# A change to a kernel

A Trainium2 kernel in Tile for eight cores. Each change is traced through the code before it is run; then its result is given, and at the end why.

## The inputs

From the reference program:

~~~python
kernel_name = 'mk_xattn_ffn_d1_seqx_r4_6728f7'
~~~

The reference program's inputs, by name, type and shape, before any split over the cores:

~~~text
x: bfloat16 [4, 1024, 256]
ctx_1024: bfloat16 [4, 64, 256]
L0_xattn_Wq: bfloat16 [256, 256]
L0_xattn_bq: bfloat16 [256]
L0_xattn_Wk: bfloat16 [256, 256]
L0_xattn_bk: bfloat16 [256]
L0_xattn_Wv: bfloat16 [256, 256]
L0_xattn_bv: bfloat16 [256]
L0_ffn_gate_w: bfloat16 [256, 8]
L0_ffn_w1: bfloat16 [8, 256, 1024]
L0_ffn_w2: bfloat16 [8, 1024, 256]
~~~

## The kernel

This version passes the check below. Lines that stand in the diff are not repeated here, as marked.

~~~python
import concourse.bass as bass
from concourse import mybir
from concourse.libnrt import PhysicalAddress, get_dma_mask_from_physical, logical_to_physical_core_id
from concourse.masks import make_identity, make_upper_triangular
BF = mybir.dt.bfloat16
F32 = mybir.dt.float32
U32 = mybir.dt.uint32
# ... lines 8 to 14 stand in the diff
    return {
        "x": (batch, "hbm", None),
        "ctx_1024": (batch, None, None),
        "L0_ffn_w1": ("hbm", None, None),
        "L0_ffn_w2": ("hbm", None, None),
    }
def phys_of(arm, rank):
    return logical_to_physical_core_id(arm.logical - arm.logical % 8 + rank, arm.node_id_4 & 1, trn_type="TRN2")
def send(cc, arm, rank, src, dst, sem):
    ph = phys_of(arm, rank)
    pa = PhysicalAddress.from_phys(ph)
    mask = get_dma_mask_from_physical(arm.pa.phys, ph)
    return bass.RemoteDMATransfer(
        dma_engine_mask=mask, src=src, dst=bass.Dst(dst, rid=pa.rid, pnc=pa.pnc, write_sem=sem.sem)
    )
def engines_between(arm, a, b):
    return bin(get_dma_mask_from_physical(phys_of(arm, a), phys_of(arm, b))).count("1")
def kernel(tc, ins, outs):
    nc = tc.nc
    V, S, G, PE = nc.vector, nc.scalar, nc.gpsimd, nc.tensor
    out = outs[0]
    with (
        tc.sbuf_pool(name="sb", bufs=1) as sb,
        tc.sbuf_pool(name="rot", bufs=2) as rot,
        tc.psum_pool(name="ps", bufs=1) as ps,
        tc.tile_pool(name="dram", bufs=1, space=bass.MemoryType.DRAM) as dram,
    ):
        def wbank(shape, dtype=F32, name="w"):
            return ps.tile(shape, dtype, name=name, tag="w", bufs=5)
        S.preload_act_table_set("natural_log_exp_and_others")
        xs = sb.tile([128, 4, 256], BF, name="xs")
        wk = sb.tile([128, 2, 256], BF, name="wk")
        wq = sb.tile([128, 2, 256], BF, name="wq")
        wv = sb.tile([128, 2, 256], BF, name="wv")
        ctx = sb.tile([64, 256], BF, name="ctx")
        gw = sb.tile([128, 2, 8], BF, name="gw")
        brow = sb.tile([1, 2, 256], BF, name="brow")
# ... lines 52 to 88 stand in the diff
        V.memset(wide[:], 1.0)
        ones = wide[:, 0:128]
        par = nc.vector.partition_id() % 2
        sel = sb.tile([128, 2], F32, name="sel")
        V.memset(sel[:, 0:1], 0.0)
        V.memset(sel[:, 1:2], 1.0)
        epst = sb.tile([128, 1], F32, name="epst")
        V.memset(epst[:], EPS)
        mean_w = sb.tile([128, 128], BF, name="mean_w")
        V.memset(mean_w[:], 1.0 / 256)
        hcol = sb.tile([128, 2], F32, name="hcol")
        V.tensor_copy(out=hcol[:, 1:2], in_=sel[:, bass.ds(par, 1)])
# ... lines 101 to 130 stand in the diff
            for k in range(2):
                PE.matmul(p[:], lhsT=wk[:, k, 128 * m : 128 * m + 128], rhs=wq[:, k], start=k == 0, stop=k == 1)
            S.copy(out=gT[:, m], in_=p[:])
        ctxT = sb.tile([128, 2, 64], BF, name="ctxT")
        p = wbank([128, 2, 64], BF, "p_ctxT")
# ... lines 136 to 148 stand in the diff
        p = wbank([128, 2], name="p_b")
        for i in range(2):
# ... lines 151 to 177 stand in the diff
            for k in range(2):
                PE.matmul(p[:, m : m + 1], lhsT=wk[:, k, 128 * m : 128 * m + 128], rhs=bq[k], start=k == 0, stop=k == 1)
        for k in range(2):
            PE.matmul(p[:, 2:10], lhsT=mean_w[:], rhs=grel[:, k], start=k == 0, stop=k == 1)
# ... lines 182 to 192 stand in the diff
        sm = sb.tile([128, 4], F32, name="sm")
        rs = sb.tile([128, 4], F32, name="rs")
        wn = sb.tile([128, 4, 64], BF, name="wn")
        a8 = sb.tile([128, 4, 8], F32, name="a8")
        for hf in range(2):
            s = wbank([128, 2, 72], name=f"sc{hf}")
            for i in range(2):
                j = 2 * hf + i
                for k in range(2):
                    PE.matmul(s[:, i], lhsT=xT[:, k, 128 * j : 128 * j + 128], rhs=mext[:, k], start=k == 0, stop=False)
                PE.matmul(s[:, i], lhsT=ones[0:1, :], rhs=rrow[:], start=False, stop=True)
# ... lines 204 to 211 stand in the diff
        p = wbank([128, 2, 8], name="p_h")
        for m in range(2):
            for k in range(2):
                PE.matmul(p[:, m], lhsT=wv[:, k, 128 * m : 128 * m + 128], rhs=mext[:, k, 64:72], start=k == 0, stop=k == 1)
        V.tensor_copy(out=wvT[:, :, 256:264], in_=p[:])
        p = wbank([128, 2], name="p_b")
        for i in range(2):
# ... lines 219 to 227 stand in the diff
            PE.matmul(p[:], lhsT=ctxT[:, k], rhs=wvT[:, k], start=k == 0, stop=False, skip_group_check=True)
# ... lines 229 to 243 stand in the diff
            p = wbank([64, 256], BF, "p_wT")
            for i in range(2):
                PE.transpose(p[:, 128 * i : 128 * i + 128], wn[:, 2 * hf + i], ident[:])
            S.copy(out=wT[:, 256 * hf : 256 * hf + 256], in_=p[:])
        for hf in range(2):
            js = slice(2 * hf, 2 * hf + 2)
            V.tensor_mul(out=a8[:, js], in0=sc[hf][:, :, 64:72], in1=std[:, js].unsqueeze(2).to_broadcast([128, 2, 8]))
        b8 = wbank([128, 4, 8], name="b8")
        for hf in range(2):
            for i in range(2):
                j = 2 * hf + i
                PE.matmul(x1[hf][:, i], lhsT=wT[:, 128 * j : 128 * j + 128], rhs=vext[:, 0:256], start=False, stop=True, skip_group_check=True)
            for i in range(2):
                j = 2 * hf + i
# ... lines 258 to 265 stand in the diff
        xo = sb.tile([128, 4, 256], BF, name="xo")
# ... lines 267 to 298 stand in the diff
        al = [sb.tile([128, 8, 256], BF, name=f"al{i}") for i in range(4)]
        shared = [pkO[:], xo[:]] + [t[:] for t in rp] + [t[:, 1:8] for t in al]
        with tc.collective(replica_groups=[list(range(8))], shared_outs=shared, sems=11) as cc:
            for arm in tc.SwitchCoreId([mybir.EngineType.Pool], n=256):
                r = arm.logical % 8
                cc.remote_dma_fused([send(cc, arm, r ^ 1, pk[:, 1], pkO[:], cc.sems[0])])
                cc.wait_inc(cc.sems[0], 16, acquire=[pkO[:]])
                cc.remote_dma_fused([send(cc, arm, r ^ 1, xm[:], xo[:], cc.sems[1])])
                cc.wait_inc(cc.sems[1], 16, acquire=[xo[:]])
            xD = dram.tile([1024, 256], BF, name="xD")
# ... lines 309 to 342 stand in the diff
            cs = sb.tile([128, ROUNDS], F32, name="cs")
            gb = sb.tile([128, ROUNDS], BF, name="gb")
            tcs = sb.tile([128, ROUNDS], F32, name="tcs")
            bmask = block[:].rearrange("p (e j) -> p e j", e=4)[:, :, 0]
            for r in range(ROUNDS):
                c = slice(r, r + 1)
                V.tensor_scalar(out=junk[:], in0=keys[0][:], scalar1=thr[:, c], scalar2=None, op0=ALU.is_ge, op1=ALU.add, accum_out=cd[:, c])
                S.activation(out=junk2[:], in_=keys[1][:], func=ACT.Sign, scale=-1.0, bias=thr[:, c], accum_out=cs[:, c])
                V.tensor_scalar(out=gb[:, c], in0=cs[:, c], scalar1=0.5, scalar2=cd[:, c], op0=ALU.mult, op1=ALU.is_le)
# ... lines 352 to 357 stand in the diff
                    V.tensor_add(out=tcs[:, c], in0=thr[:, c], in1=cst[:, c])
                    V.scalar_tensor_tensor(out=thr[:, r + 1 : r + 2], in0=jj[:, 0:1], scalar=steps[r], in1=tcs[:, c], op0=ALU.mult, op1=ALU.add)
# ... lines 360 to 385 stand in the diff
                mm(pp[:, 1], ones, rep(hs[:, 0, h], 8))
            mm(pp[:, 1, 4:8], hones[:, 0], rep(hs[:, 1, 0], 4))
            mm(pp[:, 1, 0:4], hones[:, 1], rep(hs[:, 1, 1], 4), stop=True)
            warm(ae[:, 1, 0, 0:1].to_broadcast([128, 128]), 3)
            pos = sb.tile([128, 8, 4], F32, name="pos")
            pos2 = sb.tile([128, 2, 8, 4], F32, name="pos2")
# ... lines 392 to 411 stand in the diff
            ys = [sb.tile([128, 2, 256], BF, name=f"ys{e}") for e in range(4)]
            xgs = [sb.tile([128, 2, 256], BF, name=f"xgs{e}") for e in range(4)]
            pt = [sb.tile([128, 8, 256], BF, name=f"pt{e}") for e in range(4)]
# ... lines 415 to 439 stand in the diff
                            out=xr[e][:, c], out_offset=None, in_=xD[:],
                            in_offset=bass.IndirectOffsetOnAxis(ap=rows[e][:, c : c + 1], axis=0),
                        )
                V.tensor_copy(out=tps[e][:], in_=tp[:, :, 0:1])
            def put_rows(e):
                for c in range(2):
                    G.indirect_dma_start(
                        out=zD[:], out_offset=bass.IndirectOffsetOnAxis(ap=rows[e][:, c : c + 1], axis=0),
                        in_=ys[e][:, c], in_offset=None, compute_op=ALU.add,
                    )
            def gather_transpose(e):
                p = wbank([128, 2, 256], BF, "xgT")
                for c in range(2):
                    for k in range(2):
                        PE.transpose(p[:, k, 128 * c : 128 * c + 128], xr[e][:, c, 128 * k : 128 * k + 128], ident[:])
                V.tensor_copy(out=xgs[e][:], in_=p[:])
            def ffn1(e):
                for q in range(4):
                    hp = wbank([128, 2, 256], name="hp")
                    for m in range(2):
                        hc = 2 * q + m
# ... lines 461 to 468 stand in the diff
                    V.tensor_scalar(out=ys[e][:, c], in0=yp[:], scalar1=tps[e][:, c], scalar2=None, op0=ALU.mult)
            def scatter_rows(e):
                for c in range(2):
                    V.tensor_scalar(out=sct[e - 2][:, c], in0=posr[:, e - 2], scalar1=lcol[:, c : c + 1], scalar2=None, op0=ALU.is_equal)
            obank = [None, None]
            def back(e, dst, tile_, start=False, stop=False):
                for c in range(2):
                    PE.matmul(
                        dst, lhsT=sct[e - 2][:, c, 128 * tile_ : 128 * tile_ + 128], rhs=ys[e][:, c],
                        start=start and c == 0, stop=stop and c == 1, skip_group_check=True,
                    )
# ... lines 480 to 488 stand in the diff
            slot_columns(0)
            ffn2(0)
            gather_transpose(1)
            ffn1(1)
            one_hot(3, V)
            slot_columns(3)
            put_rows(0)
            scatter_rows(2)
            scatter_rows(3)
            gather_transpose(2)
            ffn2(1)
            put_rows(1)
            for h in (1, 0):
                nc.sync.dma_start(out=z[h][:], in_=zD[512 * h : 512 * h + 512].rearrange("(j p) c -> p j c", p=128))
            ffn1(2)
            gather_transpose(3)
            ffn2(2)
            ffn1(3)
            for hf in range(2):
                obank[hf] = wbank([128, 2, 256], name=f"o{hf}")
                for i in range(2):
# ... lines 510 to 522 stand in the diff
                back(3, O(i), 4 + i, stop=True)
                S.copy(out=po[i][:], in_=O(i))
                for arm in tc.SwitchCoreId([mybir.EngineType.Pool], n=256):
                    r = arm.logical % 8
                    cc.remote_dma_fused([send(cc, arm, r ^ 1, po[i][:], rp[i][:], cc.sems[2 + i])], local_sem=cc.sems[10])
                    cc.wait_inc(cc.sems[2 + i], 16, acquire=[rp[i][:]])
            def to_first(i):
                back(3, M(i), i, stop=True)
                V.tensor_add(out=al[i][:, 0], in0=M(i), in1=rp[i][:])
                for arm in tc.SwitchCoreId([mybir.EngineType.Pool], n=256):
                    r = arm.logical % 8
                    n = sum(engines_between(arm, q, 0) for q in range(1, 8))
                    if r:
                        cc.remote_dma_fused([send(cc, arm, 0, al[i][:, 0], al[i][:, r], cc.sems[6 + i])], local_sem=cc.sems[10])
                    else:
                        cc.wait_inc(cc.sems[6 + i], n, acquire=[al[i][:, 1:8]])
            to_peer(0)
            to_peer(2)
            to_first(0)
            to_peer(1)
            to_first(2)
            to_peer(3)
            to_first(1)
            to_first(3)
            for arm in tc.SwitchCoreId([mybir.EngineType.Pool], n=256):
                r = arm.logical % 8
                n = 4 * engines_between(arm, r, r ^ 1)
                if r:
                    n += 4 * engines_between(arm, r, 0)
                cc.wait_inc(cc.sems[10], n, acquire_for_writing=[t[:] for t in po + al], block_collective=True)
            ov = out.rearrange("b s c -> (b s) c").rearrange("(r j p) c -> j p r c", r=8, p=128)
            pid_a = nc.scalar.partition_id()
            nc.scalar.dma_start(out=ov[2], in_=al[2][:], cond=pid_a < 1, cond_hint=True)
            nc.scalar.dma_start(out=ov[3], in_=al[3][:], cond=pid_a < 1, cond_hint=True)
            ordered.__exit__(None, None, None)
            pid_s = nc.sync.partition_id()
            nc.sync.dma_start(out=ov[0], in_=al[0][:], cond=pid_s < 1, cond_hint=True)
            nc.sync.dma_start(out=ov[1], in_=al[1][:], cond=pid_s < 1, cond_hint=True)
~~~

## The check

Each version is built for the chip and then run in the instruction-level simulator with its race detector on. The run must end, and the outputs must be finite and agree with the reference within bounds. A version can fail by a data race, a semaphore race, a deadlock, NaN or inf, wrong values, a read of memory that it has not written, or a refusal by the build. The simulator fills memory that was never written with NaN and refuses most reads of bytes that still belong to an earlier tile. Tile gives a tile its slot at its first write; tiles of one tag take their slots in the order in which the code first writes them, while other ready work may be reordered; a deadlock over slots is found when the kernel is built. The race detector takes semaphore waits and drains, with what follows from them, as order. Queue order serves between TensorE's matmuls and transposes, except in the row-tile case below; on another engine it does not order a compute instruction's write after an earlier compute instruction's read, whatever the distance. It also counts as data races, when nothing orders them, two engines on one PSUM bank and 32-partition quadrant, reads included; two matmuls from different row tiles of one tiling mode into one bank and quadrant; and two Pool instructions in which different Q7 cores both read or both write the same 16 partitions, the cores being counted from each operand's start partition. A wait on an engine's compute instruction covers its earlier compute instructions. Most reads of SBUF or PSUM bytes last written under another tensor's name are refused, padding included.

## Change 1, to the kernel above

~~~diff
--- before.py
+++ after.py
@@ -8,7 +8,7 @@
 ALU = mybir.AluOpType
 ACT = mybir.ActivationFunctionType
 X = mybir.AxisListType.X
-ROUNDS = 4
+ROUNDS = 3
 EPS = 1e-5
 def input_shard_spec():
     batch = ("core_a", "core_b")
@@ -52,37 +52,21 @@
         xv = ins["x"][0].rearrange("(j p) c -> p j c", p=128)
         halves = lambda name: ins[name].rearrange("(k p) d -> p k d", p=128)
         nc.sync.dma_start(out=xs[:, 0:2], in_=xv[:, 0:2])
+        nc.sync.dma_start(out=xs[:, 2:4], in_=xv[:, 2:4])
         nc.sync.dma_start(out=wk[:], in_=halves("L0_xattn_Wk"))
         nc.sync.dma_start(out=wq[:], in_=halves("L0_xattn_Wq"))
-        nc.sync.dma_start(out=xs[:, 2:4], in_=xv[:, 2:4])
         nc.sync.dma_start(out=ctx[:], in_=ins["ctx_1024"][0])
         nc.sync.dma_start(out=wv[:], in_=halves("L0_xattn_Wv"))
+        nc.sync.dma_start(out=brow[:, 1, :], in_=ins["L0_xattn_bv"][:].unsqueeze(0))
+        nc.gpsimd.dma_start(out=gw[:], in_=halves("L0_ffn_gate_w"))
         nc.gpsimd.dma_start(out=brow[:, 0, :], in_=ins["L0_xattn_bq"][:].unsqueeze(0))
-        nc.gpsimd.dma_start(out=gw[:], in_=halves("L0_ffn_gate_w"))
         ident = sb.tile([128, 128], BF, name="ident")
         make_identity(nc, ident[:])
-        nc.gpsimd.dma_start(out=brow[:, 1, :], in_=ins["L0_xattn_bv"][:].unsqueeze(0))
         w1 = [sb.tile([128, 2, 1024], BF, name=f"w1_{e}") for e in range(4)]
         w2 = [sb.tile([128, 8, 256], BF, name=f"w2_{e}") for e in range(4)]
         for e in range(4):
             nc.sync.dma_start(out=w1[e][:], in_=ins["L0_ffn_w1"][e].rearrange("(k p) h -> p k h", p=128))
             nc.sync.dma_start(out=w2[e][:], in_=ins["L0_ffn_w2"][e].rearrange("(k p) c -> p k c", p=128))
-        upper = sb.tile([128, 128], BF, name="upper")
-        make_upper_triangular(nc, upper[:], diag=False)
-        iota = sb.tile([128, 256], BF, name="iota")
-        G.iota(iota[:], [[1, 256]], base=-256, channel_multiplier=0, allow_small_or_imprecise_dtypes=True)
-        lcol = sb.tile([128, 2], F32, name="lcol")
-        G.iota(lcol[:], [[128, 2]], base=-256, channel_multiplier=1, allow_small_or_imprecise_dtypes=True)
-        off = sb.tile([128, 1], F32, name="off")
-        for g in range(4):
-            G.iota(off[32 * g : 32 * g + 32], [[0, 1]], base=0, channel_multiplier=1, allow_small_or_imprecise_dtypes=True)
-        cols = sb.tile([128, 8, 4, 3], BF, name="cols")
-        G.iota(cols[:, :, :, 1], [[128, 8], [0, 4]], base=0, channel_multiplier=0, allow_small_or_imprecise_dtypes=True)
-        G.iota(cols[:, :, :, 2], [[0, 8], [0, 4]], base=0, channel_multiplier=1, allow_small_or_imprecise_dtypes=True)
-        zero = sb.tile([128, 2048], BF, name="zero")
-        G.memset(zero[:], 0.0)
-        zD = dram.tile([1024, 256], BF, name="zD")
-        nc.sync.dma_start(out=zD[:].rearrange("(p j) c -> p (j c)", p=128), in_=zero[:])
         ordered = tc.manual_schedule(engines={mybir.EngineType.PE, mybir.EngineType.Activation, mybir.EngineType.DVE})
         ordered.__enter__()
         wide = sb.tile([128, 512], BF, name="wide")
@@ -101,30 +85,47 @@
         rrow = sb.tile([1, 72], BF, name="rrow")
         V.memset(rrow[:], 0.0)
         V.tensor_scalar(out=hcol[:, 0:1], in0=hcol[:, 1:2], scalar1=-1.0, scalar2=1.0, op0=ALU.mult, op1=ALU.add)
+        block = sb.tile([128, 128], BF, name="block")
+        lo4 = sb.tile([128, 4], F32, name="lo4")
+        hones = sb.tile([128, 2, 128], BF, name="hones")
+        steps = [32.0 ** -(r + 1) for r in range(ROUNDS)]
+        V.memset(lo4[:], -sum(steps))
+        V.memset(block[:], 0.0)
+        for g in range(4):
+            V.memset(block[32 * g : 32 * g + 32, 32 * g : 32 * g + 32], 1.0)
+        for i in range(2):
+            V.tensor_scalar(out=hones[:, i], in0=ones, scalar1=hcol[:, i : i + 1], scalar2=None, op0=ALU.mult)
         heat = ps.tile([128, 512], F32, name="heat", bufs=1)
         def warm(lhsT, n):
             for _ in range(n):
                 PE.matmul(heat[:], lhsT=lhsT, rhs=wide[:], start=True, stop=True)
-        warm(ones, 5)
+        warm(ones, 7)
         st = sb.tile([128, 4, 6], F32, name="st")
         mv = sb.tile([128, 4, 2], F32, name="mv")
         lnv = sb.tile([128, 4], F32, name="lnv")
         rstd = sb.tile([128, 4], F32, name="rstd")
         std = sb.tile([128, 4], F32, name="std")
         xn = sb.tile([128, 4, 256], BF, name="xn")
-        def stats(hf):
-            for j in (2 * hf, 2 * hf + 1):
-                V.bn_stats(out=st[:, j], in_=xs[:, j])
-            for j in (2 * hf, 2 * hf + 1):
-                V.bn_aggr(out=mv[:, j], in_=st[:, j])
+        stat = lambda j: V.bn_stats(out=st[:, j], in_=xs[:, j])
+        aggr = lambda j: V.bn_aggr(out=mv[:, j], in_=st[:, j])
         def rstds(hf):
             js = slice(2 * hf, 2 * hf + 2)
             S.activation(out=lnv[:, js], in_=mv[:, js, 1], func=ACT.Ln, bias=epst[:])
             S.activation(out=rstd[:, js], in_=lnv[:, js], func=ACT.Exp, scale=-0.5)
         def norm(j):
             V.tensor_scalar(out=xn[:, j], in0=xs[:, j], scalar1=mv[:, j, 0:1], scalar2=rstd[:, j : j + 1], op0=ALU.subtract, op1=ALU.mult)
-        stats(0)
+        stat(0)
+        stat(1)
+        stat(2)
+        aggr(0)
+        aggr(1)
+        stat(3)
         rstds(0)
+        aggr(2)
+        aggr(3)
+        norm(0)
+        norm(1)
+        rstds(1)
         gT = sb.tile([128, 2, 256], BF, name="gT")
         for m in range(2):
             p = wbank([128, 256], name="p_gT")
@@ -136,13 +137,26 @@
         for k in range(2):
             PE.transpose(p[:, k], ctx[:, 128 * k : 128 * k + 128], ident[0:64, 0:64])
         S.copy(out=ctxT[:], in_=p[:])
-        stats(1)
-        rstds(1)
+        upper = sb.tile([128, 128], BF, name="upper")
+        make_upper_triangular(nc, upper[:], diag=False)
+        iota = sb.tile([128, 256], BF, name="iota")
+        G.iota(iota[:], [[1, 256]], base=-256, channel_multiplier=0, allow_small_or_imprecise_dtypes=True)
+        lcol = sb.tile([128, 2], F32, name="lcol")
+        G.iota(lcol[:], [[128, 2]], base=-256, channel_multiplier=1, allow_small_or_imprecise_dtypes=True)
+        off = sb.tile([128, 1], F32, name="off")
+        for g in range(4):
+            G.iota(off[32 * g : 32 * g + 32], [[0, 1]], base=0, channel_multiplier=1, allow_small_or_imprecise_dtypes=True)
+        cols = sb.tile([128, 8, 4, 3], BF, name="cols")
+        G.iota(cols[:, :, :, 1], [[128, 8], [0, 4]], base=0, channel_multiplier=0, allow_small_or_imprecise_dtypes=True)
+        G.iota(cols[:, :, :, 2], [[0, 8], [0, 4]], base=0, channel_multiplier=1, allow_small_or_imprecise_dtypes=True)
+        zero = sb.tile([128, 2048], BF, name="zero")
+        G.memset(zero[:], 0.0)
+        zD = dram.tile([1024, 256], BF, name="zD")
+        nc.sync.dma_start(out=zD[:].rearrange("(p j) c -> p (j c)", p=128), in_=zero[:])
         grel = sb.tile([128, 2, 8], BF, name="grel")
         gdif = sb.tile([128, 2, 4], F32, name="gdif")
-        norm(0)
         V.tensor_sub(out=gdif[:], in0=gw[:, :, 4:8], in1=gw[:, :, 0:4])
-        norm(1)
+        norm(2)
         V.scalar_tensor_tensor(out=grel[:, :, 0:4], in0=gdif[:], scalar=hcol[:, 1:2], in1=gw[:, :, 0:4], op0=ALU.mult, op1=ALU.add)
         V.scalar_tensor_tensor(out=grel[:, :, 4:8], in0=gdif[:], scalar=hcol[:, 0:1], in1=gw[:, :, 0:4], op0=ALU.mult, op1=ALU.add)
         bcol = sb.tile([128, 4], BF, name="bcol")
@@ -151,27 +165,21 @@
             PE.matmul(p[:, i : i + 1], lhsT=brow[:, 0, 128 * i : 128 * i + 128], rhs=ones[0:1, 0:1], start=True, stop=True)
         V.tensor_copy(out=bcol[:, 0:2], in_=p[:])
         bq, bv = [[bcol[:, 2 * i + k : 2 * i + k + 1] for k in range(2)] for i in range(2)]
-        norm(2)
         norm(3)
+        xT = sb.tile([128, 2, 512], BF, name="xT")
+        def xpose(hf):
+            p = wbank([128, 2, 256], BF, "p_xT")
+            for j in (2 * hf, 2 * hf + 1):
+                for k in range(2):
+                    PE.transpose(p[:, k, 128 * (j % 2) : 128 * (j % 2) + 128], xn[:, j, 128 * k : 128 * k + 128], ident[:])
+            S.copy(out=xT[:, :, 256 * hf : 256 * hf + 256], in_=p[:])
+        xpose(0)
         mext = sb.tile([128, 2, 72], BF, name="mext")
         p = wbank([128, 2, 64], name="p_m")
         for m in range(2):
             for k in range(2):
                 PE.matmul(p[:, m], lhsT=gT[:, k, 128 * m : 128 * m + 128], rhs=ctxT[:, k], start=k == 0, stop=k == 1)
         S.copy(out=mext[:, :, 0:64], in_=p[:])
-        wvT = sb.tile([128, 2, 264], BF, name="wvT")
-        p_wvT = wbank([128, 2, 256], BF, "p_wvT")
-        for k in range(2):
-            for m in range(2):
-                PE.transpose(p_wvT[:, m, 128 * k : 128 * k + 128], wv[:, k, 128 * m : 128 * m + 128], ident[:])
-        xT = sb.tile([128, 2, 512], BF, name="xT")
-        p_xT = [wbank([128, 2, 256], BF, "p_xT") for _ in range(2)]
-        def xpose(hf):
-            for j in (2 * hf, 2 * hf + 1):
-                for k in range(2):
-                    PE.transpose(p_xT[hf][:, k, 128 * (j % 2) : 128 * (j % 2) + 128], xn[:, j, 128 * k : 128 * k + 128], ident[:])
-        xpose(0)
-        S.copy(out=xT[:, :, 0:256], in_=p_xT[0][:])
         u = sb.tile([128, 2], BF, name="u")
         p = wbank([128, 10], name="p_u")
         for m in range(2):
@@ -182,11 +190,17 @@
         V.tensor_copy(out=u[:], in_=p[:, 0:2])
         V.tensor_sub(out=mext[:, :, 64:72], in0=grel[:], in1=p[:, 2:10].unsqueeze(1).to_broadcast([128, 2, 8]))
         xpose(1)
-        V.tensor_copy(out=xT[:, :, 256:512], in_=p_xT[1][:])
         p = wbank([1, 64], name="p_r")
         for k in range(2):
             PE.matmul(p[:], lhsT=u[:, k : k + 1], rhs=ctxT[:, k], start=k == 0, stop=k == 1)
         S.copy(out=rrow[:, 0:64], in_=p[:])
+        wvT = sb.tile([128, 2, 264], BF, name="wvT")
+        p_wvT = wbank([128, 2, 256], BF, "p_wvT")
+        for k in range(2):
+            for m in range(2):
+                PE.transpose(p_wvT[:, m, 128 * k : 128 * k + 128], wv[:, k, 128 * m : 128 * m + 128], ident[:])
+        V.tensor_copy(out=wvT[:, :, 0:256], in_=p_wvT[:])
+        warm(ident[:], 2)
         sc = []
         nmx = sb.tile([128, 4], F32, name="nmx")
         ex = sb.tile([128, 4, 64], BF, name="ex")
@@ -204,8 +218,6 @@
             sc.append(s)
             js = slice(2 * hf, 2 * hf + 2)
             V.reduce_max(out=nmx[:, js], in_=s[:, :, 0:64], axis=X, negate=True)
-            if hf == 0:
-                V.tensor_copy(out=wvT[:, :, 0:256], in_=p_wvT[:])
             for i in range(2):
                 j = 2 * hf + i
                 S.activation(out=ex[:, j], in_=s[:, i, 0:64], func=ACT.Exp, bias=nmx[:, j : j + 1], accum_out=sm[:, j : j + 1])
@@ -219,9 +231,6 @@
             PE.matmul(p[:, i : i + 1], lhsT=brow[:, 1, 128 * i : 128 * i + 128], rhs=ones[0:1, 0:1], start=True, stop=True)
         V.tensor_copy(out=bcol[:, 2:4], in_=p[:])
         x1 = [ps.tile([128, 2, 256], F32, name=f"x1_{hf}", bufs=1) for hf in range(2)]
-        for hf in range(2):
-            for i in range(2):
-                PE.matmul(x1[hf][:, i], lhsT=ident[:], rhs=xs[:, 2 * hf + i], start=i == 0, stop=False, skip_group_check=True)
         vext = sb.tile([64, 264], BF, name="vext")
         p = wbank([64, 264], name="p_v")
         for k in range(2):
@@ -229,15 +238,23 @@
         PE.matmul(p[:, 0:256], lhsT=ones[0:1, 0:64], rhs=brow[:, 1], start=False, stop=False, skip_group_check=True)
         for k in range(2):
             PE.matmul(p[:, 256:264], lhsT=bv[k].to_broadcast([128, 64]), rhs=mext[:, k, 64:72], start=False, stop=k == 1, skip_group_check=True)
+        S.copy(out=vext[:], in_=p[:])
         wT = sb.tile([64, 512], BF, name="wT")
+        for hf in range(2):
+            for i in range(2):
+                PE.matmul(x1[hf][:, i], lhsT=ident[:], rhs=xs[:, 2 * hf + i], start=i == 0, stop=False, skip_group_check=True)
         def soften(hf):
             js = slice(2 * hf, 2 * hf + 2)
             V.reciprocal(out=rs[:, js], in_=sm[:, js])
             V.tensor_mul(out=wn[:, js], in0=ex[:, js], in1=rs[:, js].unsqueeze(2).to_broadcast([128, 2, 64]))
         soften(0)
-        V.tensor_copy(out=vext[:], in_=p[:])
         soften(1)
         S.activation(out=std[:], in_=lnv[:], func=ACT.Exp, scale=0.5)
+        thr = sb.tile([128, ROUNDS], F32, name="thr")
+        cst = sb.tile([128, ROUNDS], F32, name="cst")
+        V.tensor_scalar(out=thr[:, 0:1], in0=off[:], scalar1=steps[0], scalar2=None, op0=ALU.mult)
+        for r in range(ROUNDS - 1):
+            V.tensor_scalar(out=cst[:, r : r + 1], in0=off[:], scalar1=steps[r + 1] - steps[r], scalar2=-steps[r], op0=ALU.mult, op1=ALU.add)
         st1 = sb.tile([128, 4, 6], F32, name="st1")
         mv1 = sb.tile([128, 4, 2], F32, name="mv1")
         for hf in range(2):
@@ -258,8 +275,9 @@
                 PE.matmul(b8[:, j], lhsT=wT[:, 128 * j : 128 * j + 128], rhs=vext[:, 256:264], start=True, stop=True)
             for i in range(2):
                 V.bn_stats(out=st1[:, 2 * hf + i], in_=x1[hf][:, i])
-        warm(ident[:], 6)
+        warm(ident[:], 9)
         lnv1 = sb.tile([128, 4], F32, name="lnv1")
+        lns = sb.tile([128, 4], F32, name="lns")
         rstd1 = sb.tile([128, 4], F32, name="rstd1")
         nmr1 = sb.tile([128, 4], F32, name="nmr1")
         xm = sb.tile([128, 4, 256], BF, name="xm")
@@ -267,32 +285,41 @@
         lg = sb.tile([128, 4, 8], F32, name="lg")
         lg2 = sb.tile([128, 4, 8], F32, name="lg2")
         lge = sb.tile([128, 4, 8], F32, name="lge")
+        root = sb.tile([128, 4, 8], F32, name="root")
         gmx = sb.tile([128, 4], F32, name="gmx")
-        prob = sb.tile([128, 4, 8], F32, name="prob")
+        key = sb.tile([128, 4, 8], F32, name="key")
+        gsum = sb.tile([128, 4], F32, name="gsum")
+        scale = sb.tile([128, 4], F32, name="scale")
         bc = lambda t: t.unsqueeze(2).to_broadcast([128, 4, 8])
+        V.tensor_add(out=lg[:], in0=b8[:], in1=a8[:])
         for j in range(4):
             V.bn_aggr(out=mv1[:, j], in_=st1[:, j])
+        V.reduce_max(out=gmx[:], in_=lg[:], axis=X)
         S.activation(out=lnv1[:], in_=mv1[:, :, 1], func=ACT.Ln, bias=epst[:])
         S.activation(out=rstd1[:], in_=lnv1[:], func=ACT.Exp, scale=-0.5)
-        V.tensor_add(out=lg[:], in0=b8[:], in1=a8[:])
-        V.reduce_max(out=gmx[:], in_=lg[:], axis=X)
         V.tensor_sub(out=lg2[:], in0=lg[:], in1=bc(gmx[:]))
         V.tensor_mul(out=lg[:], in0=lg2[:], in1=bc(rstd1[:]))
+        V.scalar_tensor_tensor(out=nmr1[:], in0=mv1[:, :, 0], scalar=-1.0, in1=rstd1[:], op0=ALU.mult, op1=ALU.mult)
         S.activation(out=lge[:], in_=lg[:], func=ACT.Exp)
-        V.scalar_tensor_tensor(out=nmr1[:], in0=mv1[:, :, 0], scalar=-1.0, in1=rstd1[:], op0=ALU.mult, op1=ALU.mult)
-        gsum = sb.tile([128, 4], F32, name="gsum")
+        S.activation(out=root[:], in_=lg[:], func=ACT.Exp, scale=0.25)
         V.reduce_sum(out=gsum[:], in_=lge[:], axis=X)
-        V.reciprocal(out=gmx[:], in_=gsum[:])
+        S.activation(out=lns[:], in_=gsum[:], func=ACT.Ln)
+        S.activation(out=scale[:], in_=lns[:], func=ACT.Exp, scale=-0.25)
         pk = sb.tile([128, 2, 2, 4, 4], BF, name="pk")
         pkO = sb.tile([128, 2, 4, 4], BF, name="pkO")
-        rb = gmx[:].unsqueeze(2).to_broadcast([128, 4, 4])
+        rb = scale[:].unsqueeze(2).to_broadcast([128, 4, 4])
+        V.tensor_mul(out=pk[:, 1, 0], in0=root[:, :, 4:8], in1=rb)
+        V.tensor_mul(out=key[:], in0=root[:], in1=bc(scale[:]))
+        V.tensor_mul(out=pk[:, 0, 0], in0=root[:, :, 0:4], in1=rb)
         for i in (1, 0):
-            es = slice(4 * i, 4 * i + 4)
-            V.tensor_mul(out=pk[:, i, 0], in0=lge[:, :, es], in1=rb)
-            V.tensor_mul(out=prob[:, :, es], in0=lge[:, :, es], in1=rb)
-        for i in (1, 0):
-            V.tensor_sub(out=pk[:, i, 1], in0=prob[:, :, 4 * i : 4 * i + 4], in1=pk[:, i, 0])
-        for j in range(4):
+            V.tensor_sub(out=pk[:, i, 1], in0=key[:, :, 4 * i : 4 * i + 4], in1=pk[:, i, 0])
+        pb = [[sb.tile([128, 4, 128], BF, name=f"pb{h}{s}") for s in range(2)] for h in range(2)]
+        spread = lambda h, s: pb[h][s][:].rearrange("p j (e q) -> p j e q", e=4)
+        wide_of = lambda t: t.unsqueeze(3).to_broadcast([128, 4, 4, 32])
+        for s in range(2):
+            V.tensor_copy(out=spread(0, s), in_=wide_of(pk[:, 0, s]))
+        V.tensor_scalar(out=xm[:, 3], in0=x1[1][:, 1], scalar1=rstd1[:, 3:4], scalar2=nmr1[:, 3:4], op0=ALU.mult, op1=ALU.add)
+        for j in range(3):
             S.activation(out=xm[:, j], in_=x1[j // 2][:, j % 2], func=ACT.Identity, bias=nmr1[:, j : j + 1], scale=rstd1[:, j : j + 1])
         po = [sb.tile([128, 256], BF, name=f"po{i}") for i in range(4)]
         rp = [sb.tile([128, 256], BF, name=f"rp{i}") for i in range(4)]
@@ -309,34 +336,21 @@
             xDv = xD[:].rearrange("(j p) c -> p j c", p=128)
             nc.sync.dma_start(out=xDv[:, 0:4], in_=xm[:])
             nc.sync.dma_start(out=xDv[:, 4:8], in_=xo[:])
-            block = sb.tile([128, 128], BF, name="block")
-            steps = [32.0 ** -(r + 1) for r in range(ROUNDS)]
-            thr = sb.tile([128, ROUNDS], F32, name="thr")
-            cst = sb.tile([128, ROUNDS], F32, name="cst")
-            lo4 = sb.tile([128, 4], F32, name="lo4")
-            hones = sb.tile([128, 2, 128], BF, name="hones")
-            V.memset(lo4[:], -sum(steps))
-            V.memset(block[:], 0.0)
-            for g in range(4):
-                V.memset(block[32 * g : 32 * g + 32, 32 * g : 32 * g + 32], 1.0)
-            for i in range(2):
-                V.tensor_scalar(out=hones[:, i], in0=ones, scalar1=hcol[:, i : i + 1], scalar2=None, op0=ALU.mult)
-            V.tensor_scalar(out=thr[:, 0:1], in0=off[:], scalar1=steps[0], scalar2=None, op0=ALU.mult)
-            for r in range(ROUNDS - 1):
-                V.tensor_scalar(out=cst[:, r : r + 1], in0=off[:], scalar1=steps[r + 1] - steps[r], scalar2=-steps[r], op0=ALU.mult, op1=ALU.add)
             pks = [pk[:, 0], pkO[:]]
             ptile = lambda s, j: pks[j // 4][:, s, j % 4]
-            pb = [[sb.tile([128, 4, 128], BF, name=f"pb{h}{s}") for s in range(2)] for h in range(2)]
             kt = sb.tile([128, 8, 4], F32, name="kt")
+            kt2 = sb.tile([128, 8, 4], F32, name="kt2")
+            kq = sb.tile([128, 2, 8, 4], F32, name="kq")
+            bc8 = lambda t: t.unsqueeze(1).to_broadcast([128, 8, 4])
             keys = [wbank([128, 512], name=f"keys{h}") for h in range(2)]
             for h in range(2):
+                for s in range(2) if h else ():
+                    (S.copy if s else V.tensor_copy)(out=spread(h, s), in_=wide_of(pkO[:, s]))
                 for s in range(2):
-                    V.tensor_copy(
-                        out=pb[h][s][:].rearrange("p j (e q) -> p j e q", e=4),
-                        in_=pks[h][:, s].unsqueeze(3).to_broadcast([128, 4, 4, 32]),
-                    )
                     for j in range(4):
                         PE.matmul(keys[h][:, 128 * j : 128 * j + 128], lhsT=pb[h][s][:, j], rhs=ident[:], start=s == 0 and j == 0, stop=s == 1, skip_group_check=True)
+                if h == 0:
+                    warm(ident[:], 4)
             junk = sb.tile([128, 512], BF, name="junk")
             junk2 = sb.tile([128, 512], BF, name="junk2")
             cd = sb.tile([128, ROUNDS], F32, name="cd")
@@ -352,6 +366,11 @@
                 if r == 0:
                     for h in range(2):
                         V.tensor_add(out=kt[:, 4 * h : 4 * h + 4], in0=pks[h][:, 0], in1=pks[h][:, 1])
+                if r + 1 == ROUNDS:
+                    S.preload_act_table_set("gelu_and_others")
+                    V.tensor_sub(out=kt2[:], in0=kt[:], in1=bc8(lo4[:]))
+                    V.tensor_scalar(out=kq[:, 1], in0=kt2[:], scalar1=1.0 / steps[-1], scalar2=None, op0=ALU.mult)
+                    V.tensor_scalar(out=kq[:, 0], in0=kt2[:], scalar1=1.0 / steps[-1], scalar2=-1.0, op0=ALU.mult, op1=ALU.add)
                 jj = wbank([128, 5], name="jj")
                 if r + 1 < ROUNDS:
                     PE.matmul(jj[:, 0:1], lhsT=block[:], rhs=gb[:, c], start=True, stop=True)
@@ -360,26 +379,24 @@
                 jl = wbank([128, 4], name="jl")
                 PE.matmul(jl[:], lhsT=gb[:, c].to_broadcast([128, 128]), rhs=bmask, start=True, stop=True)
                 warm(gb[:, c].to_broadcast([128, 128]), 3)
-                V.scalar_tensor_tensor(out=lo4[:], in0=jl[:], scalar=steps[r], in1=lo4[:], op0=ALU.mult, op1=ALU.add)
-            hi4 = sb.tile([128, 4], F32, name="hi4")
-            V.tensor_scalar(out=hi4[:], in0=lo4[:], scalar1=steps[-1], scalar2=None, op0=ALU.add)
+                if r + 1 < ROUNDS:
+                    V.scalar_tensor_tensor(out=lo4[:], in0=jl[:], scalar=steps[r], in1=lo4[:], op0=ALU.mult, op1=ALU.add)
             ae = sb.tile([128, 2, 8, 4], BF, name="ae")
             ge = sb.tile([128, 8, 4], BF, name="ge")
-            bc8 = lambda t: t.unsqueeze(1).to_broadcast([128, 8, 4])
-            V.tensor_tensor(out=ae[:, 0], in0=kt[:], in1=bc8(hi4[:]), op=ALU.is_gt)
-            V.tensor_tensor(out=ge[:], in0=kt[:], in1=bc8(lo4[:]), op=ALU.is_ge)
-            V.tensor_sub(out=ae[:, 1], in0=ge[:], in1=ae[:, 0])
+            V.tensor_tensor(out=ae[:, 0], in0=kq[:, 0], in1=bc8(jl[:]), op=ALU.is_gt)
+            V.tensor_tensor(out=ge[:], in0=kq[:, 1], in1=bc8(jl[:]), op=ALU.is_ge)
             hs = sb.tile([128, 2, 2, 4], BF, name="hs")
             with nc.allow_low_precision(reason="counts of at most four"):
                 for a in range(2):
                     V.reduce_sum(out=hs[:, a], in_=ae[:, a].rearrange("p (h j) e -> p h e j", h=2), axis=X)
+                    if a == 0:
+                        V.tensor_sub(out=ae[:, 1], in0=ge[:], in1=ae[:, 0])
             pp = wbank([128, 2, 8, 4], name="pp")
             mm = lambda o, l, r_, start=False, stop=False: PE.matmul(o, lhsT=l, rhs=r_, start=start, stop=stop, skip_group_check=True)
             mm(pp[:], upper[:], ae[:], start=True)
             for h in range(2):
                 for i in range(3):
-                    for a in range(2):
-                        mm(pp[:, a, 4 * h + i + 1 : 4 * h + 4], ones, ae[:, a, 4 * h + i : 4 * h + i + 1].to_broadcast([128, 3 - i, 4]))
+                    mm(pp[:, :, 4 * h + i + 1 : 4 * h + 4], ones, ae[:, :, 4 * h + i : 4 * h + i + 1].to_broadcast([128, 2, 3 - i, 4]))
             rep = lambda t, n: t.unsqueeze(1).to_broadcast([128, n, 4])
             mm(pp[:, 0, 4:8], ones, rep(hs[:, 0, 0], 4))
             for h in range(2):
@@ -392,20 +409,6 @@
             posb = sb.tile([128, 4, 8], BF, name="posb")
             V.scalar_tensor_tensor(out=pos2[:], in0=pp[:], scalar=-256.0, in1=ae[:], op0=ALU.add, op1=ALU.mult)
             V.tensor_add(out=pos[:], in0=pos2[:, 0], in1=pos2[:, 1])
-            V.tensor_copy(out=posb[:], in_=pos[:].rearrange("p j e -> p e j"))
-            p = wbank([32, 128], BF, "p_pos")
-            PE.transpose(p[:], posb[:].rearrange("p e j -> p (e j)"), ident[:])
-            posT = sb.tile([32, 128], BF, name="posT")
-            S.copy(out=posT[:], in_=p[:])
-            posD = dram.tile([32, 128], BF, name="posD")
-            posr = sb.tile([128, 2, 1024], BF, name="posr")
-            nc.sync.dma_start(out=posD[:], in_=posT[:])
-            nc.sync.dma_start(out=posr[:], in_=posD[16:32].rearrange("(o a) b -> o (a b)", o=1).to_broadcast([128, 2048]))
-            ordered.__exit__(None, None, None)
-            ordered = tc.manual_schedule(engines={mybir.EngineType.PE})
-            ordered.__enter__()
-            for h in range(2):
-                V.tensor_copy(out=cols[:, 4 * h : 4 * h + 4, :, 0], in_=pks[h][:, 0])
             sct = [sb.tile([128, 2, 1024], BF, name=f"sct{e}") for e in range(2)]
             rows = [sb.tile([128, 2], U32, name=f"rows{e}") for e in range(4)]
             z = [sb.tile([128, 4, 256], BF, name=f"z{h}") for h in range(2)]
@@ -415,25 +418,23 @@
             xr = [sb.tile([128, 2, 256], BF, name=f"xr{e}") for e in range(4)]
             hT = [sb.tile([128, 8, 256], BF, name=f"hT{e}") for e in range(4)]
             tps = [sb.tile([128, 2, 1], F32, name=f"tps{e}") for e in range(4)]
-            def one_hot(e, eng):
-                for j in range(8):
+            def one_hot(e, eng, tiles=range(8)):
+                for j in tiles:
                     eng.tensor_scalar(out=pt[e][:, j], in0=iota[:], scalar1=pos[:, j, e : e + 1], scalar2=None, op0=ALU.is_equal)
-            def gather_matmul(e):
+            def gather_matmul(e, tiles):
                 xg = [wbank([128, 256], name="xg") for _ in range(2)]
-                for j in range(8):
+                for j in tiles:
                     for k in range(2):
                         src = (xm if j < 4 else xo)[:, j % 4, 128 * k : 128 * k + 128]
                         PE.matmul(xg[k][:], lhsT=src, rhs=pt[e][:, j], start=j == 0, stop=j == 7)
-                for k in range(2):
-                    (S.copy if k else V.tensor_copy)(out=xgs[e][:, k], in_=xg[k][:])
+                return xg
             def slot_columns(e):
                 tp = wbank([128, 2, 3], name="tp")
                 for c in range(2):
                     for j in range(8):
                         PE.matmul(tp[:, c], lhsT=pt[e][:, j, 128 * c : 128 * c + 128], rhs=cols[:, j, e], start=j == 0, stop=j == 7)
-                tmp = rot.tile([128, 2], F32, name="tmp")
-                V.tensor_copy(out=tmp[:], in_=tp[:, :, 1])
-                V.tensor_add(out=rows[e][:], in0=tmp[:], in1=tp[:, :, 2])
+                with nc.allow_low_precision(reason="row numbers below 1024"):
+                    V.reduce_sum(out=rows[e][:], in_=tp[:, :, 1:3], axis=X)
                 if e:
                     for c in range(2):
                         G.indirect_dma_start(
@@ -461,8 +462,13 @@
                         for k in range(2):
                             PE.matmul(hp[:, m], lhsT=w1[e][:, k, 128 * hc : 128 * hc + 128], rhs=xgs[e][:, k], start=k == 0, stop=k == 1)
                     S.activation(out=hT[e][:, 2 * q : 2 * q + 2], in_=hp[:], func=ACT.Gelu)
-            def ffn2(e):
+            def O_rest():
+                for i in (0, 2, 1, 3):
+                    PE.matmul(O(i), lhsT=ident[:], rhs=z[1][:, i], start=False, stop=False, skip_group_check=True)
+            def ffn2(e, between=None):
                 for c in range(2):
+                    if c and between:
+                        between()
                     yp = wbank([128, 256], name="yp")
                     for hc in range(8):
                         PE.matmul(yp[:], lhsT=hT[e][:, hc, 128 * c : 128 * c + 128], rhs=w2[e][:, hc], start=hc == 0, stop=hc == 7)
@@ -480,9 +486,26 @@
             O = lambda i: obank[i // 2][:, i % 2]
             M = lambda i: x1[i // 2][:, i % 2]
             one_hot(0, V)
-            one_hot(1, V)
-            gather_matmul(0)
+            V.tensor_copy(out=posb[:], in_=pos[:].rearrange("p j e -> p e j"))
+            xg = gather_matmul(0, range(8))
+            p = wbank([32, 128], BF, "p_pos")
+            PE.transpose(p[:], posb[:].rearrange("p e j -> p (e j)"), ident[:])
+            posT = sb.tile([32, 128], BF, name="posT")
+            posD = dram.tile([32, 128], BF, name="posD")
+            posr = sb.tile([128, 2, 1024], BF, name="posr")
+            one_hot(1, V, range(4))
+            V.tensor_copy(out=xgs[0][:, 0], in_=xg[0][:])
+            S.copy(out=xgs[0][:, 1], in_=xg[1][:])
+            one_hot(1, V, range(4, 8))
+            S.copy(out=posT[:], in_=p[:])
+            nc.sync.dma_start(out=posD[:], in_=posT[:])
+            nc.sync.dma_start(out=posr[:], in_=posD[16:32].rearrange("(o a) b -> o (a b)", o=1).to_broadcast([128, 2048]))
+            V.tensor_mul(out=kt2[:], in0=kt[:], in1=kt[:])
+            V.tensor_mul(out=cols[:, :, :, 0], in0=kt2[:], in1=kt2[:])
             slot_columns(1)
+            ordered.__exit__(None, None, None)
+            ordered = tc.manual_schedule(engines={mybir.EngineType.PE})
+            ordered.__enter__()
             ffn1(0)
             one_hot(2, V)
             slot_columns(2)
@@ -510,13 +533,11 @@
                     back(2, obank[hf][:, i], 4 + 2 * hf + i, start=i == 0)
             for i in range(4):
                 back(2, M(i), i)
-            ffn2(3)
+            ffn2(3, O_rest)
             ordered.__exit__(None, None, None)
             ordered = tc.manual_schedule(engines={mybir.EngineType.PE, mybir.EngineType.Activation, mybir.EngineType.DVE})
             ordered.__enter__()
             order = (0, 2, 1, 3)
-            for i in order:
-                PE.matmul(O(i), lhsT=ident[:], rhs=z[1][:, i], start=False, stop=False, skip_group_check=True)
             for i in order:
                 PE.matmul(M(i), lhsT=ident[:], rhs=z[0][:, i], start=False, stop=False, skip_group_check=True)
             def to_peer(i):
~~~

### Trace

1. Hunks in order.
 a. `ROUNDS` 4 to 3: `thr`, `cst`, `cd`, `cs`, `gb`, `tcs`, `steps`.
 b. Loads reordered; `brow[:, 1]` moves to the sync queue; the Pool constants and the `zD` clear leave the head.
 c. `block`, `lo4`, `hones` and `steps` move up; statistics and norms are interleaved.
 d. Pool constants reappear after `ctxT`; `xpose` takes one "w" tile per call; `p_wvT` moves after `p_r`.
 e. `vext` is copied by ScalarE at once; the `x1` identity matmuls move after `p_v`; `thr`, `cst` move up.
 f. Keys become fourth roots of the probabilities: `root`, `lns`, `scale`, `key`; `pb[0]` fills early; VectorE makes `xm[:, 3]`.
 g. Final comparison goes through `kt2`, `kq`; the Gelu set is preloaded.
 h. Merged `pp` matmuls; `cols[..., 0]` from a fourth power; `rows` by `reduce_sum`; the position transpose moves; the three-engine order extends to `slot_columns(1)`.
 i. `O_rest` runs inside `ffn2(3, O_rest)`.

2. Moved constants. `thr[:, 0:1]` reads `off`; the four `G.iota(off[32 * g ...])` precede it. `hones` reads `ones` and both `hcol` columns; the `V.tensor_scalar(out=hcol[:, 0:1]...` stands just above. `upper` is first read at `mm(pp[:], upper[:]...`, `cols` at `slot_columns(1)`, `iota` at `one_hot(0, V)`, `zD` at `put_rows(0)`. Every writer precedes its reader under the same tile name, so Tile's tracked dependencies bind them.

3. Does moving the Pool block make a Q7 overlap? Apart from DMAs, the printed Pool sequence is still identity, upper, iota, lcol, off, cols, zero. The four `off` writes cover partitions 0-31, 32-63, 64-95, 96-127, disjoint; `cols` planes 1 and 2 are different bytes. Neither two of the four `off` writes nor the two `cols` writes put different cores on one place; the `off` writes from partitions 32, 64 and 96 do so against the full-width writes, but they did before the move too.

4. Early engine order. VectorE: stat 0, 1, 2, aggr 0, 1, stat 3, aggr 2, 3, norm 0, 1. ScalarE's `rstds(0)` reads `mv[:, 0:2, 1]`, which aggr 0 and 1 wrote; `norm(0)` waits for that; `rstds(1)` needs aggr 2 and 3. `norm(2)` and `norm(3)` follow. No engine waits for something later in its own order.

5. "w" slots, five. p_gT, p_gT, p_ctxT, p_b, p_xT, p_m, p_u, p_xT, p_r, p_wvT are each read right after their matmuls. sc0 and sc1 stay until `V.tensor_mul(out=a8...`; with them come p_h, p_b, p_v, p_wT, p_wT. The first p_wT takes the slot of p_wvT or an older one; p_h through p_v are evacuated before it in the listing. Then b8, keys0, keys1 (both live through the rounds), jj0, jl0, jj1, jl1, jl2: jj2 is never written, so it takes no slot. At jl1 the live set is keys0, keys1, jj1, jl1 and at most jl0. pp comes after jl2. xg, xg, p_pos and tp follow: p_pos is read by `S.copy(out=posT...` before tp's reader, and pp by `pos2` before any of them. No slot cycle.

6. Does ScalarE's `vext` copy read the right `p`? It stands directly after the last `p[:, 256:264]` matmul, before the name is rebound to p_wT. Yes. The `x1` order: identity with `start=i == 0` clears the whole bank, i=1 finds clear bits and overwrites, then the `wT` matmuls add. As the Trainium skill states for PSUM accumulation, only the first matmul in the bank has the clearing flag; that is kept.

7. Key arithmetic. `lg` after subtracting the maximum is at most 0, so `root` = exp(lg/4) lies in (0, 1]. `gsum` is at least 1, `scale` = gsum^(-1/4), finite. `key` = p^(1/4). `pk[:, i, 0]` is the bf16 rounding of the same product, `pk[:, i, 1]` the remainder. VectorE writes both before the send of `pk[:, 1]` and before `spread(0, s)` reads `pk[:, 0, s]`. `spread` has shape [128, 4, 4, 32] and `wide_of` gives the same.

8. `xm[:, 3]` on VectorE reads `x1[1][:, 1]`; ScalarE at j=2 reads `x1[1][:, 0]`, the same bank. A collision? Both accesses are of one tensor, and Tile's bank tracker serialises two engines on one bank of a tensor, so the ScalarE read waits. Closed.

9. Search by hand. Steps are 2^-5, 2^-10, 2^-15; `lo4` starts at minus their sum. Round 0: thr = off/32; `jl` counts satisfied thresholds, J0, at least 1; lo4 += J0·2^-5. Round 1 adds J1·2^-10. In round 2 lo4 is base − 2^-15, as the update is now under `r + 1 < ROUNDS`. `kt2` = kt − lo4; kq[1] = kt2·2^15, and kq[1] >= J2 means kt >= lo4 + J2·2^-15, the old lower bound. kq[0] = kq[1] − 1 > J2 is the old `hi4` test. `kt2` is written in round 2, after round 1's lo4 update in VectorE order. lo4 is an exact multiple of 2^-15 and the scale is a power of two, so any rounding is far below a bin.

10. Does a 2^-15 bin select wrong tokens? A key near 0.6 has a bin of relative width 5e-5, about 2e-4 in probability. Logits go through bf16 operands with relative steps near 4e-3, so rank swaps from the bin are smaller than those already present. Bin members beyond 256 get pos >= 0 and match no `iota` value (-256 to -1), so counts stay right. A key of h=1 equal to a threshold counts half through Sign; the threshold then settles one bin lower, and the key still falls in the `ge` group. The bounds themselves are not printed.

11. Final comparisons. `jl` after the loop is the last round's tile; `bc8(jl[:])` is one PSUM operand beside SBUF `kq`, legal for VectorE. `ae[:, 1]` is written after `hs[:, 0]` and before the a=1 reduction reads it. The merged matmul's output `pp[:, :, 4h+i+1 : 4h+4]` has shape [128, 2, 3−i, 4]; rhs broadcast from [128, 2, 1, 4]: at i=0 24 columns, at i=2 8. The sums are those of the two former matmuls.

12. Gelu preload: placed after round 2's Sign on ScalarE in fixed order; only copies precede the Gelu. Closed.

13. `cols[..., 0]` = kt^4 = p, rounded to bf16 as before. `kt2` is overwritten only after both `kq` reads, all VectorE under Tile's tracking. `rows` is `reduce_sum` over `tp[:, :, 1:3]`, shape [128, 2, 2] to [128, 2]: at most 896 + 127 = 1023, exact in fp32, into U32 under `allow_low_precision`. An empty `rot` pool costs nothing.

14. Extended order. VectorE: one_hot 0, `posb`, half of one_hot 1, xgs[0][:, 0], other half, squares, then the slot readers. PE: gather 0, transpose of `posb`, tp. ScalarE: xgs[0][:, 1], posT. Of VectorE's items in this list PE's gather needs `pt[0]` only, its transpose `posb`; neither awaits a later item. No cycle. Both xgs halves are written before `ffn1(0)`.

15. `O_rest` calls `O`, bound before the call; obank is filled by `back(2, ...)` earlier with `start=i == 0` per bank. z[1] depends on `put_rows(0)` and `put_rows(1)`, fed by ys[0] and ys[1], finished on PE earlier. At that point o0, o1 and the yp tiles fill at most four slots. `to_peer` closes each O with `back(3)` afterwards, as ys[3] requires.

16. Remote semaphores, counts and the final `wait_inc` are untouched. SBUF growth is a few hundred bytes, against `hi4` and `tmp` gone.

17. Weighing: no fault found. The riskiest new access is the last comparison through `kq` with an un-updated `lo4`, closed by `if r + 1 < ROUNDS:` and the `kt2` subtraction in the same round. What remains is the tolerance to coarser bins and the helper inside the manual order. A pass is forecast.

Verdict before the run: it passes the check (chance of passing: 86 in 100).

### Result

The version passed the check.

## Why change 1 passed

A near version read memory that it had not written, or went out of bounds:

~~~text
concourse.bass_interp.WorkerFailure: Worker process crashed during simulation: 1 (exit code 1), 2 (exit code 1), 3 (exit code 1), 4 (exit code 1), 5 (exit code 1), 6 (exit code 1), 7 (exit code 1), 8 (exit code 1)
Worker 1 raised RuntimeError: Attempt to read data for sbuf tensor xm_389 (id: 68) accessed memory that's partially uninitialized
(The other workers' errors are in this exception's `raised`, and on stderr.)
~~~

From that version to this one:

~~~diff
--- before.py
+++ after.py
@@ -314,4 +314,10 @@
         for i in (1, 0):
             V.tensor_sub(out=pk[:, i, 1], in0=key[:, :, 4 * i : 4 * i + 4], in1=pk[:, i, 0])
+        pb = [[sb.tile([128, 4, 128], BF, name=f"pb{h}{s}") for s in range(2)] for h in range(2)]
+        spread = lambda h, s: pb[h][s][:].rearrange("p j (e q) -> p j e q", e=4)
+        wide_of = lambda t: t.unsqueeze(3).to_broadcast([128, 4, 4, 32])
+        for s in range(2):
+            V.tensor_copy(out=spread(0, s), in_=wide_of(pk[:, 0, s]))
+        V.tensor_scalar(out=xm[:, 3], in0=x1[1][:, 1], scalar1=rstd1[:, 3:4], scalar2=nmr1[:, 3:4], op0=ALU.mult, op1=ALU.add)
         for j in range(3):
             S.activation(out=xm[:, j], in_=x1[j // 2][:, j % 2], func=ACT.Identity, bias=nmr1[:, j : j + 1], scale=rstd1[:, j : j + 1])
@@ -333,5 +339,4 @@
             pks = [pk[:, 0], pkO[:]]
             ptile = lambda s, j: pks[j // 4][:, s, j % 4]
-            pb = [[sb.tile([128, 4, 128], BF, name=f"pb{h}{s}") for s in range(2)] for h in range(2)]
             kt = sb.tile([128, 8, 4], F32, name="kt")
             kt2 = sb.tile([128, 8, 4], F32, name="kt2")
@@ -340,11 +345,6 @@
             keys = [wbank([128, 512], name=f"keys{h}") for h in range(2)]
             for h in range(2):
-                for s in range(2):
-                    (S.copy if h and s else V.tensor_copy)(
-                        out=pb[h][s][:].rearrange("p j (e q) -> p j e q", e=4),
-                        in_=pks[h][:, s].unsqueeze(3).to_broadcast([128, 4, 4, 32]),
-                    )
-                if h == 0:
-                    V.tensor_scalar(out=xm[:, 3], in0=x1[1][:, 1], scalar1=rstd1[:, 3:4], scalar2=nmr1[:, 3:4], op0=ALU.mult, op1=ALU.add)
+                for s in range(2) if h else ():
+                    (S.copy if s else V.tensor_copy)(out=spread(h, s), in_=wide_of(pkO[:, s]))
                 for s in range(2):
                     for j in range(4):
~~~

The near version broke at the fourth quarter of `xm`. Change 1 cuts ScalarE's loop to `for j in range(3):` and gives `xm[:, 3]` to VectorE. The remote send `send(cc, arm, r ^ 1, xm[:], xo[:], cc.sems[1])` reads all of `xm`, and so does the DMA into `xDv[:, 0:4]`. Tile orders a read behind writes already traced, so all four writes must stand above that send. In the passing version `V.tensor_scalar(out=xm[:, 3], ...)` stands directly before the ScalarE loop, ahead of `with tc.collective(...)`.

In the near version the same instruction stood inside the `keys` loop, under `if h == 0:`, below both readers. The send, first of the two in the code, could take `xm[:, 3]` before any write. The message names `xm_389` as "partially uninitialized", which fits three written quarters of four; it does not name the reader, so the send is the likely one, the DMA the other candidate. The `pb` lines moved with it are not named in the message.

The rule comes from the code and the message: the write must be traced before the whole-tile read. The selection arithmetic is shown only by the run agreeing within the bounds.

On a chip. No chip run of this version is shown, and a pass in the simulator leaves that open.

The trace in hindsight. The forecast was right, but no step traced `xm[:, 3]` to its reader: step 8 looked only at the shared bank of `x1[1]`, and step 17 ranked `kq` riskiest. Step 5's remark that the first p_wT takes "the slot of p_wvT or an older one" is not shown by the code: five tiles of the tag, sc0, sc1, p_h, p_b and p_v, are first written between p_wvT and it, and sc0 and sc1 are still held, so with five slots it may equally take the slot of p_h, p_b or p_v. Those three are read out before it in the listing, so the step's conclusion stands. Step 16's estimate holds: per partition the new tiles `root`, `key`, `kt2` and `kq` take 128 + 128 + 128 + 256 = 640 bytes, and `lns` and `scale` 32 each after padding, 704 in all; besides `hi4` and `tmp`, `prob`, 128 bytes, is also gone. The pass settles step 10's open tolerance for these inputs.

To carry over. When one slice of a tile is moved to another engine or place, check that its write still stands in the code above every read of the whole tile, remote sends and DMAs included.
